# A change to a kernel

A Trainium2 kernel in raw Bass. Each change is traced through the code before it is run; then its result is given, and at the end why.

## The inputs

The reference program's inputs, by name, type and shape:

~~~text
L0_attn_a_u: float32 [1, 2048, 256]
L0_attn_a_W_in: float32 [1288, 256]
L0_attn_a_conv_w: float32 [768, 4]
L0_attn_a_conv_b: float32 [768]
L0_attn_a_dt_bias: float32 [8]
L0_attn_a_A_log: float32 [8]
L0_attn_a_Dp: float32 [8]
L0_attn_a_norm_w: float32 [512]
L0_attn_a_W_out: float32 [256, 512]
L0_attn_b_norm1_w: float32 [256]
L0_attn_b_left_W: float32 [256, 256]
L0_attn_b_left_b: float32 [256]
L0_attn_b_right_W: float32 [256, 256]
L0_attn_b_right_b: float32 [256]
L0_attn_b_conv_w: float32 [4, 256]
L0_attn_b_conv_b: float32 [256]
L0_attn_b_ga_W: float32 [256, 256]
L0_attn_b_ga_b: float32 [256]
L0_attn_b_gx_W: float32 [256, 256]
L0_attn_b_gx_b: float32 [256]
L0_attn_b_a_param: float32 [256]
L0_attn_b_out_W: float32 [256, 256]
L0_attn_b_out_b: float32 [256]
L0_attn_b_norm2_w: float32 [256]
L0_attn_b_up1_W: float32 [256, 768]
L0_attn_b_up1_b: float32 [768]
L0_attn_b_up2_W: float32 [256, 768]
L0_attn_b_up2_b: float32 [768]
L0_attn_b_down_W: float32 [768, 256]
L0_attn_b_down_b: float32 [256]
L0_ffn_router_w: float32 [256, 8]
L0_ffn_gate_w: float32 [8, 256, 512]
L0_ffn_up_w: float32 [8, 256, 512]
L0_ffn_down_w: float32 [8, 512, 256]
~~~

## The kernel

This version passes the check below. Parts that the changes do not touch are left out, as marked.

~~~python
from contextlib import ExitStack
import numpy as np
import concourse.bass as bass
from concourse import mybir
F32 = mybir.dt.float32
I32 = mybir.dt.int32
U32 = mybir.dt.uint32
ALU = mybir.AluOpType
ACT = mybir.ActivationFunctionType
AX = mybir.AxisListType
P = 128
TOKENS, D = 2048, 256
KD = D // P
NT = TOKENS // P
NS = NT // 2
ST = 2 * P
DI, DS, NH, DH, TAPS = 512, 128, 8, 64, 4
KI = DI // P
CB = (DI + 2 * DS) // P
XBC0 = DI
DT0 = DI + CB * P
DPROJ = DT0 + NH
ATANH = (2.000000007877749, 0.6666631593507903, 0.40024853723562315, 0.2796141883332212, 0.28174657270344106)
E, FI = 8, 512
KF = FI // P
F, KU = 768, 768 // P
C_RGLRU = 8.0
MAXT = NT + E + 1
ROOM = NT
MEAN, RSTD, PROB, ID = D, D + 1, D + 2, D + 3
ROW = D + 4
PIECES = 3
START = 2
def after(n):
    return START + (max(n, 0) if isinstance(n, int) else n)
def at(s, per, k=None):
    return after(s * per + (per if k is None else k))
# ... lines 38 to 40 left out
class Memory:
    def __init__(self, nc, ctx):
        self.nc, self.ctx = nc, ctx
    def sb(self, name, shape, dt=F32):
        return self.ctx.enter_context(self.nc.sbuf_tensor(name, shape, dt))
    def banks(self, name):
        return [self.ctx.enter_context(self.nc.psum_tensor(f"{name}{i}", [P, 512], F32)) for i in range(8)]
    def sem(self, name):
        return self.ctx.enter_context(self.nc.semaphore(name))
# ... lines 50 to 70 stand in the diff
def make_constants(m, zeros, zeros_made, cum):
# ... lines 72 to 83 left out
        "part": m.sb("part", [P, 1]),
    }
    ready, filled = m.sem("const_ready"), m.sem("const_filled")
    def fill(g):
# ... lines 88 to 107 left out
                            pattern=[[col, P]], channel_multiplier=row).then_inc(ready, 1)
# ... lines 109 to 114 stand in the diff
    rank_bank = rank_bank or bank
    rows = rows_of or (lambda s: xs)
    sb = m.sb
# ... lines 118 to 124 left out
    xsT, nmr = sb(tag + "xsT", [P, KD, ST]), sb(tag + "nmr", [P, 2])
# ... lines 126 to 134 stand in the diff
    hot_of, pos_of = (
# ... lines 136 to 204 left out
        def step(instruction):
            n[0] += 1
            instruction.then_inc(step_done, 1)
            v.wait_ge(step_done, at(s, NR, n[0]))
# ... lines 209 to 211 left out
        step = stepper(v, s, n)
# ... lines 213 to 224 left out
        step = stepper(v, s, n)
# ... lines 226 to 290 left out
        def step(instruction):
            n[0] += 1
            instruction.then_inc(group_step, 1)
            v.wait_ge(group_step, n[0])
# ... lines 295 to 311 left out
        step(v.tensor_scalar(row, row, float(P), c["part"][:, :], ALU.mult, ALU.add))
# ... lines 313 to 319 left out
def mamba_phase(nc, a, c, w, x, r, slots_in, x_loaded, load_router, load_expert_part, fill_slots, later_loop_sems):
    ident, tri_le, tri_gt, ones = c["ident"], c["tri_le"], c["tri_gt"], c["ones"]
    with ExitStack() as ctx:
        m = Phase(nc, ctx)
        sb, sem = m.sb, m.sem
# ... lines 325 to 329 left out
        conv_w, conv_b = sb("conv_w", [P, CB, TAPS]), sb("conv_b", [P, CB])
        norm_w = sb("norm_w", [P, KI])
        dt_bias, neg_a, d_skip = sb("dt_bias", [P, NH]), sb("neg_a", [P, NH]), sb("d_skip", [P, NH])
# ... lines 333 to 348 left out
        L = [sb(f"L{q}", [P, NH, P]) for q in range(2)]
# ... lines 350 to 357 left out
        win_raw = xc_both[:, :, :, :].rearrange("p q b t -> p (q b t)")[:, 0:11 * D].rearrange("p (r d) -> p r d", d=D)
        wout_raw = L[0][:, :, :].rearrange("p h t -> p (h t)")[:, 0:2 * DI].rearrange("p (r i) -> p r i", i=DI)
        win_loaded = [sem(f"win_loaded{k}") for k in range(3)]
# ... lines 361 to 367 stand in the diff
         mask_done) = (m.loop_sem("a_" + n) for n in (
             "stats_done mv_done veps_done rstd_done xn_done xnT_ps xnT_done xbc_ps xpre_done tap0_done conv_step "
             "halo_done xc_done dt_ps dt_exp_done dt_step sums_ps sums_done less_done grown_done csT_ps csT_done "
# ... lines 371 to 381 left out
        R = router_stage(
# ... lines 383 to 708 left out
        def act_slot_1(act, s):
            n = s + 1
            if s:
# ... lines 712 to 717 stand in the diff
                act_L(act, n, 0)
# ... lines 719 to 740 left out
            v.tensor_reduce(c["part"][:, :], tri_gt[:, :], AX.X, ALU.add).then_inc(part_done, 1)
# ... lines 742 to 765 left out
        def dve_conv(v, s, g, taps=(2, 1, 0)):
# ... lines 767 to 779 left out
            def step(instruction):
                done[0] += 1
                instruction.then_inc(dt_step, 1)
                v.wait_ge(dt_step, at(k, NDT, done[0]))
# ... lines 784 to 847 left out
        def dve_before(v):
# ... lines 849 to 862 left out
# ... lines 863 to 868 stand in the diff
            n, ahead = s + 1, s + 1 < NS
# ... lines 870 to 892 left out
        def dve_slot_1(v, s):
# ... lines 894 to 903 left out
            if n + 1 < NS:
# ... lines 905 to 916 stand in the diff
        def pool_rstd(g_, k):
            t0, t1 = BATCH[k]
            eps, half_neg = (c[n][:, 0:1].to_broadcast([P, t1 - t0]) for n in ("eps", "half_neg"))
            g_.wait_ge(mv_done, after(t1))
            g_.tensor_tensor(veps[:, t0:t1], mv[:, t0:t1, 1], eps, ALU.add).then_inc(veps_done, 1)
            g_.wait_ge(veps_done, after(k + 1))
# ... lines 923 to 1006 left out
        def pool_end(g_):
            R0, R2, R3, R4 = R["pool"]
# ... lines 1009 to 1019 left out
        def sp_csb(sp, g):
            sp.wait_ge(L_done, after(g - 1))
            sp.dma_start(csb[g % 2], c["csd"][head_cols(g), :].rearrange("h t -> (h t)").partition_broadcast(P)).then_inc(
                csb_in[g % 2], 16)
# ... lines 1024 to 1039 stand in the diff
                for t in range(4):
                    sp.wait_ge(x_loaded[t], 16)
                sp.wait_ge(par_loaded, 16 * 6)
                load_expert_part(sp, 1)
                sp_cs_out(sp, 0)
                sp_csb(sp, 0)
                sp_csb(sp, 1)
                fill_slots(sp, 0)
                sp_csb(sp, 2)
                sp_csb(sp, 3)
                load_expert_part(sp, 2)
                sp_cs_out(sp, 1)
                sp_csb(sp, 4)
                sp_csb(sp, 5)
                load_expert_part(sp, 3)
                for g in range(6, NT):
                    sp_csb(sp, g)
                    if g - 5 < NS:
                        fill_slots(sp, g - 5)
                sp.wait_ge(L_done, after(NT))
                load_expert_part(sp, 4)
            @block.tensor
            def _(pe):
                pe.wait_ge(c["ready"], 3)
                pe_setup(pe)
                pe.wait_ge(w["loaded"][0], 16)
                pe_before(pe)
                for s in range(NS):
                    pe_slot(pe, s, 0)
                    pe_slot(pe, s, 1)
# ... lines 1070 to 1083 stand in the diff
                    act_slot_0(act, s)
                    act_slot_1(act, s)
                act_end(act)
            @block.vector
            def _(v):
                v.wait_ge(c["ready"], 3)
                dve_stats(v, 0, 4)
                dve_setup(v)
                dve_before(v)
                for s in range(NS):
                    dve_slot_0(v, s)
                    dve_slot_1(v, s)
                dve_end(v)
            @block.gpsimd
            def _(g_):
                c["fill"](g_)
                pool_before(g_)
                for s in range(NS):
                    pool_slot(g_, s, 0)
                    pool_slot(g_, s, 1)
                pool_end(g_)
    return m
class MoeSems:
    def __init__(self, m, tag):
        self.loop_sems = [m.sem(tag + n) for n in (
# ... lines 1109 to 1115 stand in the diff
        sb = m.sb
# ... lines 1117 to 1123 left out
        waits_passed, waits_passed_g = sems.waits_passed, sems.waits_passed_g
        xin_loaded, xres_loaded, y_stored = sems.xin_loaded, sems.xres_loaded, sems.y_stored
        (picked, picked_again, xs_done, xT_ps, xT_done, gu_ps, sg_done, h_done, hT_ps, hT_done, y_ps,
# ... lines 1127 to 1137 stand in the diff
            return e.value_load(table[0:1, bass.ds(s, 1)], min_val=0, max_val=E - 1)
        def pe_x(pe, s):
            pe.wait_ge(xs_done, after(s + 1))
# ... lines 1141 to 1166 left out
        def act_x(act, s):
            act.wait_ge(xT_ps, after(s + 1))
            act.activation(xT[:, :, :].rearrange("p k t -> p (k t)"), b[0][:, 0:D], ACT.Copy).then_inc(xT_done, 1)
        def act_up(act, s, between=lambda: None):
            act.wait_ge(gu_ps, after(s * 2 + 1))
# ... lines 1172 to 1177 stand in the diff
            v.tensor_scalar(xs[:, :], xin[:, 0:D], xin[:, MEAN:MEAN + 1], xin[:, RSTD:RSTD + 1], ALU.subtract,
                            ALU.mult).then_inc(xs_done, 1)
# ... lines 1180 to 1208 left out
        def pool_load_again(g, s):
            g.wait_ge(y_done, after(s * 2))
            wait_apart(g, waits_passed_g, picked_again, after(s + 1))
            g.indirect_dma_start(xres[:, :], None, slots_in[:, :], bass.IndirectOffsetOnAxis(rows_now[1][:, 0:1], 0)).then_inc(
                xres_loaded, 16)
        def pool_store(g, s):
            wait_apart(g, waits_passed_g, y_done, after(s * 2 + 2))
            g.indirect_dma_start(dst, bass.IndirectOffsetOnAxis(token[:, 0:1], 0), yout[:, :], None).then_inc(y_stored, 16)
        def pool_tile(g, s):
# ... lines 1218 to 1225 stand in the diff
                for s in w["loaded"][1:]:
                    pe.wait_ge(s, 16)
                pe_x(pe, 0)
                tiles(pe, pe_up, pe_down)
            @block.scalar
# ... lines 1231 to 1237 stand in the diff
                dve_pick_again(v, 0)
                dve_x(v, 0)
                tiles(v, dve_up, dve_down)
            @block.gpsimd
            def _(g):
                g.wait_ge(r["scattered"][rows_from], 32 * NS)
                pool_load(g, 0)
                pool_load_again(g, 0)
                pool_load(g, 1)
                g.memset(r["cum"][:, :, :], 0.0)
                early = max(1, -(-len(prepare) // PIECES))
                assert early <= NT
                for s in range(early):
                    pool_tile(g, s)
                    for piece in prepare[s * PIECES:(s + 1) * PIECES]:
                        piece(g)
                with g.Fori(early, load_count(g)) as s:
                    pool_tile(g, s)
                pool_store(g, g.value_load(small_i[0:1, 2:3], min_val=NT - 1, max_val=NT + E - 2))
            @block.sync
            def _(sp):
                stores = sp.value_load(small_i[0:1, 1:2], min_val=16 * NT, max_val=16 * (NT + E - 1))
                wait_apart(sp, waits_passed, y_stored, stores)
                if then:
                    then(sp)
                wait_apart(sp, waits_passed, xres_loaded, stores)
                wait_apart(sp, waits_passed, xin_loaded, stores + 32)
def griffin_weights(m, a):
    w, loads = {}, []
    for name, rows, cols in (("left_W", D, D), ("right_W", D, D), ("ga_W", D, D), ("gx_W", D, D), ("out_W", D, D),
                             ("up1_W", D, F), ("up2_W", D, F), ("down_W", F, D)):
# ... lines 1269 to 1275 stand in the diff
    loads.append((w["g_conv_w"][:, :, :], a["g_conv_w"].rearrange("t (k p) -> p t k", p=P)))
    for name in ("out_b", "down_b"):
        w[name] = m.sb("g_" + name, [P, D])
# ... lines 1279 to 1285 stand in the diff
        g.wait_ge(prepared, 1)
        g.tensor_tensor(w["tap_b"][:, :], w["tap_b"][:, :], w["g_conv_b"][:, :], ALU.add).then_inc(prepared, 1)
# ... lines 1288 to 1304 stand in the diff
            ("stats", [P, 2, 6]), ("mv", [P, 2, 2]), ("rstd", [P, 2, 1]), ("veps", [P, 2, 1])))
# ... lines 1306 to 1309 left out
        rpre, xcv = sb("g_rpre", [P, KD, TAPS - 1 + ST]), sb("g_xcv", [P, KD, ST])
# ... lines 1311 to 1336 stand in the diff
            for t in range(2):
                for k in range(KD):
                    last = pe.transpose(bank[:, k * ST + t * P:k * ST + (t + 1) * P], src[:, t, k * P:(k + 1) * P], ident[:, :])
# ... lines 1340 to 1346 left out
        def pe_A0(pe, s, q):
# ... lines 1348 to 1357 stand in the diff
            pe_features(pe, b[1], "ga_W", xcv).then_inc(S["gate_ps"], 1)
            pe.wait_ge(S["left_done"], at(s, 2))
            pe_features(pe, b[2], "gx_W", xcv).then_inc(S["gate_ps"], 1)
        def pe_out(pe, s, q):
            pe.wait_ge(S["prod_done"], after(s + 1))
# ... lines 1363 to 1380 left out
        def pe_down(pe, s):
# ... lines 1382 to 1387 left out
            last.then_inc(S["down_ps"], 1)
        def pe_body(pe, s, q, ahead, behind):
            R1, R2, R3 = R["pe"]
# ... lines 1391 to 1396 stand in the diff
                R1(pe, s - 1, 1 - q)
            if ahead:
                pe_A2(pe, s + 1, 1 - q)
            if behind:
                R2(pe, s - 1, 1 - q)
            if ahead > 1:
# ... lines 1403 to 1409 stand in the diff
            pe_down(pe, NS - 1)
            for piece in R["pe"]:
                piece(pe, NS - 1, 1)
            pe_group(pe)
        def act_A0(act, s, q):
# ... lines 1415 to 1421 stand in the diff
            act.wait_ge(S["u_done"], after(s))
            for j in range(KD):
                act.activation(rpre[:, j, TAPS - 1:], b[1][:, j * ST:(j + 1) * ST], ACT.Identity,
# ... lines 1425 to 1430 stand in the diff
                act.activation(left[q][:, j, :], b[2][:, j * ST:(j + 1) * ST], ACT.Gelu, bias=w["left_b"][:, j:j + 1]).then_inc(
                    S["left_done"], 1)
        def act_A2(act, s, q):
            act.wait_ge(S["tl_done"], after(2 * s))
            act.wait_ge(S["u_done"], after(s))
# ... lines 1436 to 1440 left out
        def act_A3(act, s, q):
# ... lines 1442 to 1448 left out
        def act_root(act, s, q):
# ... lines 1450 to 1461 left out
        def act_up(act, s, f0):
            for f in range(f0, f0 + KU // 2):
                act.wait_ge(S["up_ps"], at(s, KU, f + 1))
                act.wait_ge(S["m_done"], after(KU * s + f - 2))
                act.activation(gl[f % 3][:, :], up_banks[f % 3][:, 0:ST], ACT.Gelu, bias=w["up1_b"][:, f:f + 1]).then_inc(
                    S["gl_done"], 1)
        def act_body(act, s, q, ahead, behind):
# ... lines 1469 to 1474 stand in the diff
            if ahead:
                act_A2(act, s + 1, 1 - q)
                act_A3(act, s + 1, 1 - q)
            if behind:
                R2(act, s - 1, 1 - q)
            if ahead:
                act_root(act, s + 1, 1 - q)
            if ahead > 1:
# ... lines 1483 to 1517 stand in the diff
                    v.wait_ge(r["x1_in"][n], 16)
            wait_apart(v, passed_v, S["norm_step"], at(s, 6, 0))
# ... lines 1520 to 1536 left out
                v.tensor_scalar(xn[:, t, :], xl[:, t, :], s1[:, t, :], None, ALU.mult).then_inc(S["xn_done"], 1)
# ... lines 1538 to 1547 left out
            v.tensor_copy(rpre[:, :, 0:TAPS - 1], rpre[:, :, ST:ST + TAPS - 1]).then_inc(S["halo_done"], 1)
# ... lines 1549 to 1556 left out
            v.tensor_tensor(a2[:, :, :], a[:, :, :], a[:, :, :], ALU.mult).then_inc(S["a2_done"], 1)
# ... lines 1558 to 1563 left out
            v.tensor_tensor(u[:, :, :], u[:, :, :], tl[:, :, :], ALU.mult).then_inc(S["b_done"], 1)
# ... lines 1565 to 1572 left out
            v.tensor_tensor(prod[q][:, :, :], left[q][:, :, :], u[:, :, :], ALU.mult).then_inc(S["prod_done"], 1)
            v.tensor_copy(carry[:, :], u[:, :, ST - 1]).then_inc(S["carry_done"], 1)
# ... lines 1575 to 1585 left out
                v.tensor_scalar(x1n[:, t, :], x1[:, t, :], s2[:, t:t + 1], None, ALU.mult).then_inc(S["x1n_done"], 1)
        def dve_m(v, s, f0, f1):
            for f in range(f0, f1):
                v.wait_ge(S["gl_done"], at(s, KU, f + 1))
                v.wait_ge(S["down_ps"], after(s))
                v.scalar_tensor_tensor(out=mT[:, f, :], in0=up_banks[f % 3][:, ST:2 * ST], scalar=w["up2_b"][:, f:f + 1],
                                       in1=gl[f % 3][:, :], op0=ALU.add, op1=ALU.mult).then_inc(S["m_done"], 1)
# ... lines 1593 to 1597 left out
        def dve_body(v, s, q, ahead, behind):
# ... lines 1599 to 1614 left out
            if ahead > 1:
                dve_xn(v, s + 2, q)
            if ahead:
# ... lines 1618 to 1627 stand in the diff
            dve_x(v, NS - 1, 1)
            for piece in R["dve"]:
                piece(v, NS - 1, 1)
            dve_group(v)
        def pool_norm(g, s, q):
# ... lines 1633 to 1644 left out
                g.tensor_tensor(out[:, :, :], in0, in1, op).then_inc(S["norm_step"], 1)
        def pool_biases(g, s, q):
# ... lines 1647 to 1651 left out
        def pool_s2(g, s):
            g.wait_ge(S["sq_done"], at(s, 2))
            g.tensor_tensor(mse[:, :], ms[:, :], eps8[:, :], ALU.add).then_inc(S["mse_done"], 1)
            g.wait_ge(S["mse_done"], after(s + 1))
            g.wait_ge(S["x1n_done"], after(2 * s))
            g.tensor_tensor(s2[:, :], mse[:, :], c["half_neg"][:, :], ALU.pow).then_inc(S["s2_done"], 1)
        def pool_xadd(g, s):
            wait_apart(g, passed_g, S["xdb_done"], after(s + 1))
            g.tensor_tensor(xt2(s), xt2(s), x1[:, :, :], ALU.add).then_inc(S["xadd_done"], 1)
# ... lines 1661 to 1679 stand in the diff
            for piece, s in first:
                piece(e, s, s)
            body(e, 0, 0, 2, False)
            with e.Fori(0, NS // 2 - 2) as i:
                body(e, 2 * i + 1, 1, 2, True)
                body(e, 2 * i + 2, 0, 2, True)
# ... lines 1686 to 1705 stand in the diff
                dve_setup(v)
                program(v, (*((piece, s) for s in range(2) for piece in (dve_stats, dve_xl, dve_xn)), (dve_conv, 0), (dve_q, 0),
                            (dve_scan, 0)), dve_body, dve_end)
                v.wait_ge(R["noted"], after(NS))
            @block.gpsimd
# ... lines 1711 to 1717 stand in the diff
          "router": "L0_ffn_router_w", "gate": "L0_ffn_gate_w", "up": "L0_ffn_up_w", "down": "L0_ffn_down_w",
# ... lines 1719 to 1722 left out
def build(nc, a, out):
    with ExitStack() as ctx:
        m = Memory(nc, ctx)
# ... lines 1726 to 1731 stand in the diff
        x_loaded = [m.sem(f"x_loaded{t}") for t in range(4)]
        zeros, zeros_made, slots_filled = m.sb("zeros", [P, ROW]), m.sem("zeros_made"), m.sem("slots_filled")
# ... lines 1734 to 1737 left out
             "down": m.sb("down", [P, E, KF, D]), "loaded": [m.sem(f"experts_loaded{k}") for k in range(5)]}
        slots_in = nc.dram_tensor("slots_in", (E * ROOM * P, ROW), F32).ap()
        x1 = nc.dram_tensor("x1", (TOKENS, D), F32).ap()
# ... lines 1741 to 1752 left out
        def load_router(sp):
            sp.dma_start(w["router"][:, :, :], a["router"].rearrange("(k p) e -> p k e", p=P)).then_inc(w["loaded"][0], 16)
        moe_sems = {tag: MoeSems(m, tag) for tag in ("f1_", "f2_")}
        mamba = mamba_phase(nc, a, c, w, x, r, slots_in, x_loaded, load_router, load_expert_part, fill_slots,
                            [s for sems in moe_sems.values() for s in sems.loop_sems])
        gw, loads = griffin_weights(m, a)
        griffin_loaded = m.sem("griffin_loaded")
        def load_griffin(dst, src):
            def piece(g):
                g.dma_start(dst, src, allow_slow_non_contiguous=True).then_inc(griffin_loaded, 16)
            return piece
        def load_x1(sp, s0, s1):
# ... lines 1765 to 1775 stand in the diff
# ... lines 1776 to 1788 left out
~~~

## The check

Each version is built for the chip and then run in the instruction-level simulator with its race detector on. The run must end, and the outputs must be finite and agree with the reference within bounds. A version can fail by a data race, a semaphore race, a deadlock, NaN or inf, wrong values, a read of memory that it has not written, or a refusal by the build. The simulator fills memory that was never written with NaN and refuses most reads of bytes that still belong to an earlier tile. The race detector takes semaphore waits and drains, with what follows from them, as order. Queue order serves between TensorE's matmuls and transposes, except in the row-tile case below; on another engine it does not order a compute instruction's write after an earlier compute instruction's read, whatever the distance. It also counts as data races, when nothing orders them, two engines on one PSUM bank and 32-partition quadrant, reads included; two matmuls from different row tiles of one tiling mode into one bank and quadrant; and two Pool instructions in which different Q7 cores both read or both write the same 16 partitions, the cores being counted from each operand's start partition. A wait on an engine's compute instruction covers its earlier compute instructions. Most reads of SBUF or PSUM bytes last written under another tensor's name are refused, padding included.

## Change 1, to the kernel above

~~~diff
--- before.py
+++ after.py
@@ -50,21 +50,27 @@
 class Phase(Memory):
     def __init__(self, nc, ctx):
         super().__init__(nc, ctx)
-        self.sems, self.loop_sems = [], []
+        self.sems, self.loop_sems, self.reserved = [], [], {}
     def sem(self, name):
         self.sems.append(super().sem(name))
         return self.sems[-1]
     def loop_sem(self, name):
+        if name in self.reserved:
+            return self.reserved.pop(name)
         self.loop_sems.append(self.sem(name))
         return self.loop_sems[-1]
-    def start_loop_sems(self, more=()):
+    def start_loop_sems(self, first_loads, more=()):
         loop_sems = [*self.loop_sems, *more]
         with self.nc.Block() as block:
             for n, on in enumerate((block.sync, block.scalar, block.vector, block.tensor)):
                 def _(e, n=n):
+                    if n < 2:
+                        first_loads[n](e)
                     for s in loop_sems[n::4]:
                         e.sem_inc(s, START)
                 on(_)
+    def reserve(self, names):
+        self.reserved = {n: self.loop_sem(n) for n in names}
     def clear(self, e):
         for s in self.sems:
             e.sem_clear(s)
@@ -109,6 +115,14 @@
         g.wait_ge(ready, 3)
     c["fill"], c["ready"] = fill, ready
     return c
+ROUTER_STEPS = (
+    "stats_done mv_done veps_done rstd_done xs_done xsT_ps xsT_done logit_ps er_done step_done rank_ps cum_done "
+    "noted scatter_seen nmr_done logits_out").split()
+GRIFFIN_STEPS = (
+    "stats_done mv_done norm_step xl_done xn_done xlb_done xdb_done xnT_ps xnT_done lr_ps left_done rpre_done "
+    "tap0_done conv_step halo_done gate_ps gates_done a_done tl_done a2_done q_done root_done u_done b_done "
+    "scan_done carry_done prod_done out_ps x1_done sq_done mse_done s2_done x1n_done xadd_done x1nT_ps x1nT_done "
+    "up_ps gl_done m_done down_ps x_done").split()
 def router_stage(m, c, w, x, r, slots_in, tag, bank, x_wait, pe_wait_x, pe_wait_rank,
                  rank_bank=None, rows_of=None, rows_free=None, direct=False):
     ident, tri_le, ones = c["ident"], c["tri_le"], c["ones"]
@@ -126,9 +140,7 @@
     er, sig, eq, hot, place = (sb(tag + n, [P, 2, E]) for n in "er sig eq hot place".split())
     best, pos, pos_i = sb(tag + "best", [P, 2]), sb(tag + "pos", [P, 2]), sb(tag + "pos_i", [P, 2], U32)
     (stats_done, mv_done, veps_done, rstd_done, xs_done, xsT_ps, xsT_done, logit_ps, er_done, step_done, rank_ps,
-     cum_done, noted, scatter_seen, nmr_done, logits_out) = (m.loop_sem(tag + n) for n in (
-         "stats_done mv_done veps_done rstd_done xs_done xsT_ps xsT_done logit_ps er_done step_done rank_ps "
-         "cum_done noted scatter_seen nmr_done logits_out").split())
+     cum_done, noted, scatter_seen, nmr_done, logits_out) = (m.loop_sem(tag + n) for n in ROUTER_STEPS)
     passed_v, passed_g, scattered = m.sem(tag + "passed_v"), m.sem(tag + "passed_g"), r["scattered"][tag]
     NR, HOT, PLACE = 11, 7, 8
     top_of = lambda s, q: whole(s, q)[:, :, PROB]
@@ -361,7 +373,7 @@
         win_ps, win_done = sem("win_ps"), sem("win_done")
         wout_loaded, wout_ps, wout_done = sem("wout_loaded"), sem("wout_ps"), sem("wout_done")
         par_loaded, par_done, waits_passed = sem("par_loaded"), sem("par_done"), sem("waits_passed")
-        part_done = sem("part_done")
+        part_done, soft_loaded, soft_step, soft_exp = (sem(n) for n in "part_done soft_loaded soft_step soft_exp".split())
         cs_out, csb_in = sem("cs_out"), [sem(f"csb_in{q}") for q in range(2)]
         (stats_done, mv_done, veps_done, rstd_done, xn_done, xnT_ps, xnT_done, xbc_ps, xpre_done, tap0_done, conv_step,
          halo_done, xc_done, dt_ps, dt_exp_done, dt_step, sums_ps, sums_done, less_done, grown_done, csT_ps, csT_done,
@@ -712,6 +724,8 @@
                 R["act_er"](act, s - 1)
             else:
                 act_dt(act, 1)
+                act.wait_ge(soft_step, 1)
+                act.activation(r["soft"][:, 2, :], r["soft"][:, 1, :], ACT.Exp).then_inc(soft_exp, 1)
             if s == 1:
                 act_grow(act, 1)
             if n < NS:
@@ -863,6 +877,7 @@
             dve_xn(v, 5)
             dve_xn(v, 6)
             dve_xn(v, 7)
+            dve_soft(v, 0)
             dve_M(v, 0, 0)
             dve_conv(v, 1, 0)
         def dve_slot_0(v, s):
@@ -905,12 +920,37 @@
                 dve_conv(v, n + 1, 0)
             if s:
                 R["dve"][2](v, s - 1)
+        def dve_soft(v, part):
+            n = [part]
+            def step(instruction):
+                n[0] += 1
+                instruction.then_inc(soft_step, 1)
+                v.wait_ge(soft_step, n[0])
+            vv, nv, e, den, r_, z, z2, p = (r["a_param"][:, :], *(r["soft"][:, i, :] for i in range(1, 8)))
+            if not part:
+                v.wait_ge(soft_loaded, 16)
+                step(v.scalar_tensor_tensor(out=nv, in0=vv, scalar=-1.0, in1=vv, op0=ALU.mult, op1=ALU.min))
+                return
+            v.wait_ge(soft_exp, 1)
+            step(v.tensor_scalar(den, e, 2.0, None, ALU.add))
+            step(v.reciprocal(r_, den))
+            step(v.tensor_tensor(z, e, r_, ALU.mult))
+            step(v.tensor_tensor(z2, z, z, ALU.mult))
+            step(v.tensor_scalar(p, z2, ATANH[4], ATANH[3], ALU.mult, ALU.add))
+            step(v.scalar_tensor_tensor(out=p, in0=p, scalar=0.0, in1=z2, op0=ALU.add, op1=ALU.mult))
+            step(v.scalar_tensor_tensor(out=p, in0=p, scalar=ATANH[2], in1=z2, op0=ALU.add, op1=ALU.mult))
+            step(v.scalar_tensor_tensor(out=p, in0=p, scalar=ATANH[1], in1=z2, op0=ALU.add, op1=ALU.mult))
+            step(v.scalar_tensor_tensor(out=p, in0=p, scalar=ATANH[0], in1=z, op0=ALU.add, op1=ALU.mult))
+            step(v.scalar_tensor_tensor(out=p, in0=vv, scalar=0.0, in1=p, op0=ALU.max, op1=ALU.add))
+            step(v.tensor_scalar(r["sp4"][:, :], p, -C_RGLRU / 2, None, ALU.mult))
+            step(v.tensor_scalar(r["sp4n"][:, :], p, C_RGLRU / 2, None, ALU.mult))
         def dve_end(v):
             R0, _, R2, R3 = R["dve"]
             dve_x(v, NS - 1, 1)
             R0(v, NS - 1)
             R3(v, NS - 2)
             R["dve_shift"](v, NS - 1)
+            dve_soft(v, 1)
             for piece in (R2, R3):
                 piece(v, NS - 1)
             dve_group(v)
@@ -1024,16 +1064,28 @@
         def load_x(q, t):
             q.dma_start(x[:, 4 * t:4 * t + 4, :], a["u"][0, 4 * t * P:(4 * t + 4) * P, :].rearrange(
                 "(r p) d -> p r d", p=P)).then_inc(x_loaded[t], 16)
-        m.start_loop_sems(later_loop_sems)
+        def sync_loads(sp):
+            for g, (r0, r1) in ((1, (4, 8)), (2, (8, 10)), (0, (0, 4))):
+                sp.dma_start(win_raw[:, r0:r1, :],
+                             a["W_in"][r0 * P:r1 * P, :].rearrange("(r p) d -> p r d", p=P)).then_inc(win_loaded[g], 16)
+            sp.dma_start(win_raw[0:NH, 10, :], a["W_in"][DT0:DPROJ, :]).then_inc(win_loaded[2], 16)
+            sp.dma_start(wout_raw, a["W_out"].rearrange("(r p) i -> p r i", p=P)).then_inc(wout_loaded, 16)
+            load_router(sp)
+            sp.dma_start(r["a_param"][:, :], a["a_param"].rearrange("(k p) -> p k", p=P), allow_slow_non_contiguous=True).then_inc(
+                soft_loaded, 16)
+        def scalar_loads(act):
+            load_x(act, 0)
+            act.dma_start(conv_w[:, :, :], a["conv_w"].rearrange("(r p) w -> p r w", p=P)).then_inc(par_loaded, 16)
+            for dst, src in ((conv_b, "conv_b"), (norm_w, "norm_w")):
+                act.dma_start(dst[:, :], a[src].rearrange("(r p) -> p r", p=P), allow_slow_non_contiguous=True).then_inc(par_loaded, 16)
+            for dst, src in ((dt_bias, "dt_bias"), (neg_a, "A_log"), (d_skip, "Dp")):
+                act.dma_start(dst[:, :], a[src].partition_broadcast(P)).then_inc(par_loaded, 16)
+            for t in range(1, 4):
+                load_x(act, t)
+        m.start_loop_sems((sync_loads, scalar_loads), later_loop_sems)
         with nc.Block() as block:
             @block.sync
             def _(sp):
-                for g, (r0, r1) in ((1, (4, 8)), (2, (8, 10)), (0, (0, 4))):
-                    sp.dma_start(win_raw[:, r0:r1, :],
-                                 a["W_in"][r0 * P:r1 * P, :].rearrange("(r p) d -> p r d", p=P)).then_inc(win_loaded[g], 16)
-                sp.dma_start(win_raw[0:NH, 10, :], a["W_in"][DT0:DPROJ, :]).then_inc(win_loaded[2], 16)
-                sp.dma_start(wout_raw, a["W_out"].rearrange("(r p) i -> p r i", p=P)).then_inc(wout_loaded, 16)
-                load_router(sp)
                 for k in range(3):
                     sp.wait_ge(win_loaded[k], 16 * (1 + (k == 2)))
                 sp.wait_ge(wout_loaded, 16)
@@ -1070,14 +1122,6 @@
                 pe_end(pe)
             @block.scalar
             def _(act):
-                load_x(act, 0)
-                act.dma_start(conv_w[:, :, :], a["conv_w"].rearrange("(r p) w -> p r w", p=P)).then_inc(par_loaded, 16)
-                for dst, src in ((conv_b, "conv_b"), (norm_w, "norm_w")):
-                    act.dma_start(dst[:, :], a[src].rearrange("(r p) -> p r", p=P), allow_slow_non_contiguous=True).then_inc(par_loaded, 16)
-                for dst, src in ((dt_bias, "dt_bias"), (neg_a, "A_log"), (d_skip, "Dp")):
-                    act.dma_start(dst[:, :], a[src].partition_broadcast(P)).then_inc(par_loaded, 16)
-                for t in range(1, 4):
-                    load_x(act, t)
                 act_setup(act)
                 act_before(act)
                 for s in range(NS):
@@ -1109,7 +1153,7 @@
             "picked picked_again xs_done xT_ps xT_done gu_ps sg_done h_done hT_ps hT_done y_ps y_done").split()]
         self.xin_loaded, self.xres_loaded, self.y_stored = (m.sem(tag + n) for n in "xin_loaded xres_loaded y_stored".split())
         self.waits_passed, self.waits_passed_g = (m.sem(tag + n) for n in "waits_passed waits_passed_g".split())
-def moe_phase(nc, c, w, slots_in, dst, r, rows_from, tag, sems, prepare=(), then=None):
+def moe_phase(nc, c, w, slots_in, dst, r, rows_from, tag, sems, prepare=(), scales=(), then=None):
     ident = c["ident"]
     with ExitStack() as ctx:
         m = Phase(nc, ctx)
@@ -1127,11 +1171,12 @@
          y_done) = sems.loop_sems
         def load_count(e):
             return e.value_load(small_i[0:1, 0:1], min_val=NT, max_val=NT + E - 1)
-        def tiles(e, up, down):
+        def tiles(e, up, down, fixed=2):
             up(e, 0)
-            up(e, 1, lambda: down(e, 0))
+            for s in range(1, fixed):
+                up(e, s, lambda: down(e, s - 1))
             count = load_count(e)
-            with e.Fori(2, count) as s:
+            with e.Fori(fixed, count) as s:
                 up(e, s, lambda: down(e, s - 1))
             down(e, e.value_load(small_i[0:1, 2:3], min_val=NT - 1, max_val=NT + E - 2))
         def expert_of(e, s):
@@ -1172,6 +1217,8 @@
             act.wait_ge(h_done, after(s))
             act.activation(sg[:, :], b[1][:, :], ACT.Silu).then_inc(sg_done, 1)
             act_x(act, s + 1)
+            if isinstance(s, int) and 0 <= s - (NT - len(scales)) < len(scales):
+                scales[s - (NT - len(scales))](act)
         def dve_x(v, s):
             v.wait_ge(xin_loaded, s * 16 + 16)
             v.wait_ge(xT_ps, after(s))
@@ -1218,8 +1265,8 @@
             pool_load(g, s + 2)
             if isinstance(s, int) and not s:
                 return
+            pool_load_again(g, s)
             pool_store(g, s - 1)
-            pool_load_again(g, s)
         with nc.Block() as block:
             @block.tensor
             def _(pe):
@@ -1231,7 +1278,7 @@
             def _(act):
                 act.activation(sg[:, 0:1], c["eps"][:, 0:1], ACT.Silu)
                 act_x(act, 0)
-                tiles(act, act_up, lambda *_: None)
+                tiles(act, act_up, lambda *_: None, NT if scales else 2)
             @block.vector
             def _(v):
                 dve_pick(v, 0)
@@ -1269,7 +1316,7 @@
         w[name] = m.sb("g_" + name, [P, rows // P, cols])
         loads.append((w[name][:, :, :], a[name].rearrange("(k p) f -> p k f", p=P)))
     for name, n in (("norm1_w", KD), ("left_b", KD), ("right_b", KD), ("g_conv_b", KD), ("ga_b", KD), ("gx_b", KD),
-                    ("a_param", KD), ("norm2_w", KD), ("up1_b", KU), ("up2_b", KU)):
+                    ("norm2_w", KD), ("up1_b", KU), ("up2_b", KU)):
         w[name] = m.sb("g_" + name, [P, n])
         loads.append((w[name][:, :], a[name].rearrange("(k p) -> p k", p=P)))
     w["g_conv_w"] = m.sb("g_conv_w", [P, TAPS, KD])
@@ -1279,7 +1326,7 @@
         loads.append((w[name][:, :], a[name].partition_broadcast(P)))
     w["tap_b"] = m.sb("g_tap_b", [P, KD])
     return w, loads
-def prepare_griffin_weights(w, n_loads, loaded, prepared):
+def prepare_griffin_weights(w, n_loads, loaded, prepared, scaled):
     def taps(g):
         g.wait_ge(loaded, 16 * n_loads)
         g.tensor_tensor(w["tap_b"][:, :], w["g_conv_w"][:, TAPS - 1, :], w["right_b"][:, :], ALU.mult).then_inc(prepared, 1)
@@ -1288,17 +1335,17 @@
         for name in ("ga_b", "gx_b"):
             g.tensor_scalar(w[name][:, :], w[name][:, :], 0.5, None, ALU.mult).then_inc(prepared, 1)
     def scale(name, norm, k):
-        def piece(g):
-            g.tensor_scalar(w[name][:, k, :], w[name][:, k, :], w[norm][:, k:k + 1], None, ALU.mult).then_inc(prepared, 1)
+        def piece(act):
+            act.wait_ge(loaded, 16 * n_loads)
+            act.activation(w[name][:, k, :], w[name][:, k, :], ACT.Copy, scale=w[norm][:, k:k + 1]).then_inc(scaled, 1)
         return piece
-    def end(g):
-        g.wait_ge(prepared, 4 + 4 * KD)
-    return [taps, *(scale(name, norm, k) for name, norm in (
-        ("left_W", "norm1_w"), ("right_W", "norm1_w"), ("up1_W", "norm2_w"), ("up2_W", "norm2_w")) for k in range(KD)), end]
-def griffin_phase(nc, c, w, experts, x, r, slots_in, load_x1):
+    return [taps], [scale(name, norm, k) for name, norm in (
+        ("left_W", "norm1_w"), ("right_W", "norm1_w"), ("up1_W", "norm2_w"), ("up2_W", "norm2_w")) for k in range(KD)]
+GRIFFIN_SEMS = [*("g_" + n for n in GRIFFIN_STEPS), *("rg_" + n for n in ROUTER_STEPS)]
+def griffin_phase(nc, m, c, w, experts, x, r, slots_in, load_x1):
     ident = c["ident"]
     with ExitStack() as ctx:
-        m = Phase(nc, ctx)
+        m.ctx = ctx
         sb, sem, loop_sem = m.sb, m.sem, m.loop_sem
         b = m.banks("gb")
         stats, mv, rstd, veps = (sb("g_" + n, s) for n, s in (
@@ -1311,26 +1358,21 @@
         tr, ti, a, tl, a2, u = (sb("g_" + n, [P, KD, ST]) for n in "tr ti a tl a2 u".split())
         carry = sb("g_carry", [P, KD])
         prod = [sb(f"g_prod{q}", [P, KD, ST]) for q in range(2)]
-        sp4, sp4n, soft = sb("g_sp4", [P, KD]), sb("g_sp4n", [P, KD]), sb("g_soft", [P, 8, KD])
+        sp4, sp4n = r["sp4"], r["sp4n"]
         x1, x1n, x1nT = sb("g_x1", [P, 2, D]), sb("g_x1n", [P, 2, D]), sb("g_x1nT", [P, KD, ST])
         ms, mse, s2 = sb("g_ms", [P, 2]), sb("g_mse", [P, 2]), sb("g_s2", [P, 2])
         sq = sb("g_sq", [P, 2, D], mybir.dt.bfloat16)
         gl = [sb(f"g_gl{j}", [P, ST]) for j in range(3)]
         up_banks = (b[4], b[6], b[7])
         mT = sb("g_mT", [P, KU, ST])
-        names = ("stats_done mv_done norm_step xl_done xn_done xlb_done xdb_done xnT_ps xnT_done lr_ps left_done "
-                 "rpre_done tap0_done conv_step halo_done gate_ps gates_done a_done tl_done a2_done q_done root_done "
-                 "u_done b_done scan_done carry_done prod_done out_ps x1_done sq_done mse_done s2_done x1n_done "
-                 "xadd_done x1nT_ps x1nT_done up_ps gl_done m_done down_ps x_done").split()
-        S = {n: loop_sem("g_" + n) for n in names}
+        S = {n: loop_sem("g_" + n) for n in GRIFFIN_STEPS}
         R = router_stage(m, c, experts, x, r, slots_in, "rg_", b[5],
                          x_wait=lambda v, s: v.wait_ge(S["x_done"], after(s + 1)),
                          pe_wait_x=lambda pe, s: None,
                          pe_wait_rank=lambda pe, s: None, rank_bank=b[0])
         pe_group, dve_group = group_stage(m, c, r, R, "rg_", b[3],
                                           lambda pe: pe.wait_ge(S["x_done"], after(NS)))
-        setup, exp_done, eps_made, passed_v, passed_g = (sem("g_" + n) for n in "setup exp_done eps_made passed_v passed_g".split())
-        N_SETUP = 13
+        eps_made, passed_v, passed_g = (sem("g_" + n) for n in "eps_made passed_v passed_g".split())
         xt2 = lambda s: x[:, bass.ds(2 * s, 2), :]
         row2 = lambda ap: ap.unsqueeze(1).to_broadcast([P, 2, D])
         def pe_transposes(pe, bank, src, done):
@@ -1348,10 +1390,13 @@
             pe.wait_ge(S["xn_done"], at(s, 2))
             pe.wait_ge(R["ranks_read"], R["ranks_read_after"](s - 3))
             pe_transposes(pe, b[0], xn, S["xnT_ps"])
-        def pe_A1(pe, s, q):
+        def pe_right(pe, s, q):
             pe.wait_ge(S["xnT_done"], after(s + 1))
             pe.wait_ge(S["gates_done"], after(4 * s))
             pe_features(pe, b[1], "right_W", xnT).then_inc(S["lr_ps"], 1)
+        def pe_left(pe, s, q):
+            pe.wait_ge(S["xnT_done"], after(s + 1))
+            pe.wait_ge(S["gates_done"], after(4 * s))
             pe_features(pe, b[2], "left_W", xnT).then_inc(S["lr_ps"], 1)
         def pe_A2(pe, s, q):
             pe.wait_ge(S["conv_step"], at(s, 6))
@@ -1391,6 +1436,8 @@
             pe_out(pe, s, q)
             if behind:
                 pe_down(pe, s - 1)
+            if ahead:
+                pe_left(pe, s + 1, 1 - q)
             pe_x1T(pe, s)
             pe_up(pe, s, 0)
             if behind:
@@ -1403,7 +1450,7 @@
                 pe_A0(pe, s + 2, q)
             pe_up(pe, s, KU // 2)
             if ahead > 1:
-                pe_A1(pe, s + 2, q)
+                pe_right(pe, s + 2, q)
             if behind:
                 R3(pe, s - 1, 1 - q)
         def pe_end(pe):
@@ -1415,7 +1462,7 @@
             act.wait_ge(S["xnT_ps"], after(s + 1))
             act.wait_ge(S["lr_ps"], after(2 * s))
             act.activation(xnT[:, :, :].rearrange("p k t -> p (k t)"), b[0][:, :], ACT.Copy).then_inc(S["xnT_done"], 1)
-        def act_A1(act, s, q):
+        def act_right(act, s, q):
             act.wait_ge(S["lr_ps"], at(s, 2, 1))
             act.wait_ge(S["halo_done"], after(s + 1))
             act.wait_ge(S["gate_ps"], after(2 * s))
@@ -1425,6 +1472,7 @@
                                bias=w["right_b"][:, j:j + 1]).then_inc(S["rpre_done"], 1)
                 act.activation(xcv[:, j, :], b[1][:, j * ST:(j + 1) * ST], ACT.Identity,
                                scale=w["g_conv_w"][:, TAPS - 1, j:j + 1], bias=w["tap_b"][:, j:j + 1]).then_inc(S["tap0_done"], 1)
+        def act_left(act, s, q):
             act.wait_ge(S["lr_ps"], at(s, 2, 2))
             act.wait_ge(S["prod_done"], after(s - 1))
             for j in range(KD):
@@ -1469,6 +1517,8 @@
             R1, R2 = R["act"]
             act_sq(act, s)
             act_x1T(act, s)
+            if ahead:
+                act_left(act, s + 1, 1 - q)
             act_up(act, s, 0)
             if behind:
                 R1(act, s - 1, 1 - q)
@@ -1483,35 +1533,13 @@
                 act_A0(act, s + 2, q)
             act_up(act, s, KU // 2)
             if ahead > 1:
-                act_A1(act, s + 2, q)
+                act_right(act, s + 2, q)
         def act_end(act):
             for piece in R["act"]:
                 piece(act, NS - 1, 1)
         def dve_setup(v):
-            n = [0]
-            def step(instruction):
-                n[0] += 1
-                instruction.then_inc(setup, 1)
-                v.wait_ge(setup, n[0])
             v.memset(carry[:, :], 0.0).then_inc(S["carry_done"], 1)
             v.memset(rpre[:, :, 0:TAPS - 1], 0.0).then_inc(S["halo_done"], 1)
-            vv, nv, e, den, r, z, z2, p = (soft[:, i, :] for i in range(8))
-            vv = w["a_param"][:, :]
-            step(v.scalar_tensor_tensor(out=nv, in0=vv, scalar=-1.0, in1=vv, op0=ALU.mult, op1=ALU.min))
-            v.wait_ge(exp_done, 1)
-            step(v.tensor_scalar(den, e, 2.0, None, ALU.add))
-            step(v.reciprocal(r, den))
-            step(v.tensor_tensor(z, e, r, ALU.mult))
-            step(v.tensor_tensor(z2, z, z, ALU.mult))
-            step(v.tensor_scalar(p, z2, ATANH[4], ATANH[3], ALU.mult, ALU.add))
-            step(v.scalar_tensor_tensor(out=p, in0=p, scalar=0.0, in1=z2, op0=ALU.add, op1=ALU.mult))
-            step(v.scalar_tensor_tensor(out=p, in0=p, scalar=ATANH[2], in1=z2, op0=ALU.add, op1=ALU.mult))
-            step(v.scalar_tensor_tensor(out=p, in0=p, scalar=ATANH[1], in1=z2, op0=ALU.add, op1=ALU.mult))
-            step(v.scalar_tensor_tensor(out=p, in0=p, scalar=ATANH[0], in1=z, op0=ALU.add, op1=ALU.mult))
-            step(v.scalar_tensor_tensor(out=p, in0=vv, scalar=0.0, in1=p, op0=ALU.max, op1=ALU.add))
-            step(v.tensor_scalar(sp4[:, :], p, -C_RGLRU / 2, None, ALU.mult))
-            step(v.tensor_scalar(sp4n[:, :], p, C_RGLRU / 2, None, ALU.mult))
-            assert n[0] == N_SETUP, n[0]
         def dve_stats(v, s, q):
             if isinstance(s, int) and s < 3:
                 for n in range(s, s + 1 if s < 2 else NS):
@@ -1618,10 +1646,9 @@
                 dve_q(v, s + 1, 1 - q)
             if behind:
                 R2(v, s - 1, 1 - q)
-            dve_m(v, s, 3, 5)
             if ahead:
                 dve_scan(v, s + 1, 1 - q)
-            dve_m(v, s, 5, 6)
+            dve_m(v, s, 3, 6)
             if behind:
                 R3(v, s - 1, 1 - q)
         def dve_end(v):
@@ -1661,19 +1688,22 @@
         def pool_body(g, s, q, ahead, behind):
             R0, R2, R3, R4 = R["pool"]
             pool_s2(g, s)
+            if behind and not (isinstance(s, int) and s < 2):
+                R4(g, s - 2, q)
             if ahead > 1:
                 pool_norm(g, s + 2, q)
             pool_xadd(g, s)
             if behind:
                 R0(g, s - 1, 1 - q)
             if ahead > 1:
+                g.wait_ge(S["xn_done"], at(s + 2, 2))
                 pool_biases(g, s + 2, q)
             if behind:
                 R2(g, s - 1, 1 - q)
                 R3(g, s - 1, 1 - q)
                 R["pool_scatter"](g, s - 1, 1 - q)
-                R4(g, s - 1, 1 - q)
         def pool_end(g):
+            R["pool"][3](g, NS - 2, 0)
             for piece in (*R["pool"][:3], R["pool_scatter"]):
                 piece(g, NS - 1, 1)
         def program(e, first, body, end):
@@ -1686,20 +1716,17 @@
             for s in range(NS - 3, NS):
                 body(e, s, s % 2, min(2, NS - 1 - s), True)
             end(e)
-        m.start_loop_sems()
         with nc.Block() as block:
             @block.sync
             def _(sp):
                 load_x1(sp, 2, NS)
             @block.tensor
             def _(pe):
-                program(pe, ((pe_A0, 0), (pe_A1, 0), (pe_A0, 1), (pe_A2, 0), (pe_A1, 1)), pe_body, pe_end)
+                program(pe, ((pe_A0, 0), (pe_right, 0), (pe_left, 0), (pe_A0, 1), (pe_A2, 0), (pe_right, 1)), pe_body, pe_end)
             @block.scalar
             def _(act):
-                act.wait_ge(setup, 1)
-                act.activation(soft[:, 2, :], soft[:, 1, :], ACT.Exp).then_inc(exp_done, 1)
-                act.wait_ge(setup, N_SETUP)
-                program(act, ((act_A0, 0), (act_A1, 0), (act_A0, 1), (act_A2, 0), (act_A3, 0), (act_root, 0), (act_A1, 1)), act_body,
+                program(act, ((act_A0, 0), (act_right, 0), (act_left, 0), (act_A0, 1), (act_A2, 0), (act_A3, 0), (act_root, 0),
+                              (act_right, 1)), act_body,
                         act_end)
             @block.vector
             def _(v):
@@ -1711,7 +1738,7 @@
             def _(g):
                 g.memset(eps8[:, :], 1e-8).then_inc(eps_made, 1)
                 g.wait_ge(eps_made, 1)
-                program(g, ((pool_norm, 0), (pool_biases, 0), (pool_norm, 1), (pool_biases, 1)), pool_body, pool_end)
+                program(g, ((pool_norm, 0), (pool_norm, 1), (pool_biases, 0), (pool_biases, 1)), pool_body, pool_end)
 _PARTS = {"u": "L0_attn_a_u", "W_in": "L0_attn_a_W_in", "conv_w": "L0_attn_a_conv_w", "conv_b": "L0_attn_a_conv_b",
           "dt_bias": "L0_attn_a_dt_bias", "A_log": "L0_attn_a_A_log", "Dp": "L0_attn_a_Dp",
           "norm_w": "L0_attn_a_norm_w", "W_out": "L0_attn_a_W_out",
@@ -1726,6 +1753,8 @@
         r = {"x": m.sb("x", [P, NT, ROW]), "onehot": m.sb("onehot", [P, NT, E]), "pos": m.sb("pos", [P, NT]),
              "cum": m.sb("cum", [P, 2, E]), "need": m.sb("need", [P, E]), "ends": m.sb("ends", [P, E]),
              "table": m.sb("table", [1, MAXT], I32), "rows": m.sb("rows", [P, MAXT], U32), "small_i": m.sb("small_i", [1, 3], I32),
+             "a_param": m.sb("a_param", [P, KD]), "soft": m.sb("soft", [P, 8, KD]), "sp4": m.sb("sp4", [P, KD]),
+             "sp4n": m.sb("sp4n", [P, KD]),
              "scattered": {tag: m.sem(tag + "scattered") for tag in ("ra_", "rg_")},
              "x1_in": [m.sem(f"x1_in{s}") for s in range(NS)]}
         x = r["x"][:, :, 0:D]
@@ -1765,11 +1794,16 @@
             for s in range(s0, s1):
                 sp.dma_start(x[:, 2 * s:2 * s + 2, :], x1[s * ST:(s + 1) * ST, :].rearrange("(r p) d -> p r d", p=P)).then_inc(
                     r["x1_in"][s], 16)
+        griffin = Phase(nc, ctx)
+        griffin.reserve(GRIFFIN_SEMS)
+        def start_griffin(g):
+            for s in griffin.loop_sems:
+                g.sem_inc(s, START)
         griffin_prepared = m.sem("griffin_prepared")
-        pieces = [*(load_griffin(dst, src) for dst, src in loads), mamba.clear,
-                  *prepare_griffin_weights(gw, len(loads), griffin_loaded, griffin_prepared)]
-        moe_phase(nc, c, w, slots_in, x1[:, :], r, "ra_", "f1_", moe_sems["f1_"], prepare=pieces, then=lambda sp: load_x1(sp, 0, 2))
-        griffin_phase(nc, c, gw, w, x, r, slots_in, load_x1)
+        taps, scales = prepare_griffin_weights(gw, len(loads), griffin_loaded, griffin_prepared, m.sem("griffin_scaled"))
+        pieces = [*(load_griffin(dst, src) for dst, src in loads), mamba.clear, start_griffin, *taps]
+        moe_phase(nc, c, w, slots_in, x1[:, :], r, "ra_", "f1_", moe_sems["f1_"], prepare=pieces, scales=scales, then=lambda sp: load_x1(sp, 0, 2))
+        griffin_phase(nc, griffin, c, gw, w, x, r, slots_in, load_x1)
         moe_phase(nc, c, w, slots_in, out[0, :, :], r, "rg_", "f2_", moe_sems["f2_"])
 def kernel(**inputs):
     import numpy as _np
~~~

### Trace

1. The hunks in order.
 - `Phase` gets `reserved`, `reserve` and a `loop_sem` that pops reserved names. `start_loop_sems` issues loads on sync and scalar before its increments.
 - `ROUTER_STEPS` and `GRIFFIN_STEPS` become module lists.
 - Mamba gets `soft_loaded`, `soft_step`, `soft_exp` and `dve_soft`. Its first DMAs move into the start block.
 - `moe_phase` takes `scales`. ACT unrolls `NT` tiles. `pool_load_again` moves ahead of `pool_store`.
 - Griffin weights: `a_param` leaves the loads, the 8 scalings go to ACT with `griffin_scaled`, and `end` goes.
 - Griffin: semaphores are reserved early and started by Pool. A1 splits into right (b[1]) and left (b[2]). The softplus setup goes. `dve_m` 3 to 6 follows the scan. `R4` moves to the next body, and `pool_biases` waits on `xn_done`.
 - `build`: new `r` buffers `a_param`, `soft`, `sp4`, `sp4n`, and `start_griffin`.

2. Reservation. `reserve` runs `self.loop_sem(n)` while `reserved` is still `{}`, so 41 + 16 semaphores are made and listed. Later `loop_sem("g_" + n)` and `loop_sem("rg_" + n)` pop exactly those names. `start_griffin` adds `START` to each after `mamba.clear` on the same Pool stream, so a reused mamba number is cleared before it is started. `group_step` waits on a bare `n[0]`, so it needs no start. Closed for the printed names.

3. Piece timing. Loads are 8 + 9 + 1 + 2 = 20, so there are 23 pieces and `early` = 8. `mamba.clear` is piece 20, in tile 6; `start_griffin` and `taps` fall in tile 7. Could an ACT increment of `scaled` precede the clear? The first scaling runs in `act_up` for s = 8, after `act_x(act, 9)`, which needs the load issued by `pool_load(g, s + 2)` at Pool tile 7, after tile 6's clear. Closed by that chain.

4. Scales. `act.wait_ge(loaded, 16 * n_loads)` is 320, met once Pool's tile 6 has issued all loads. Pool does not need ACT's tile 8 for that, so no cycle. The operand is an SBUF [P,1] scale on a Copy, and the Trainium skill's ScalarE page takes scale as an immediate or a per-partition pointer. ACT loops from 16 to `count`, and `count` is at least `NT`. `act_up` does not call the lambda over `s`; where it is called, it is called inside the same trip. `griffin_scaled` is never waited on, and `prepared` loses its last wait with `end`. PE's reads of the scaled weights and ACT's reads of `ga_b` therefore rest on the end of the block. The block's closing code is not printed; this stays a smaller risk.

5. Softplus. `a_param` is loaded under `soft_loaded`, and DVE waits 16. `nv` is `soft[:, 1]` with step 1. ACT in slot 1 of s = 0 waits `soft_step` 1 and writes `soft[:, 2]`. DVE at the end waits `soft_exp` 1, then steps 2 to 13, each with its own wait, so `sp4` and `sp4n` are complete before mamba's DVE block ends. The ACT wait needs only `dve_before`, which does not need slot 1. Closed by `v.wait_ge(soft_step, n[0])`.

6. Moved first loads. Their buffers are mamba's own, `r`'s and `w["router"]`, and their semaphores are plain ones waited on later. The start block held only increments before, so no earlier write loses an order. Growth is 2 + 16 + 2 + 2 words per partition.

7. MoE Pool order. `pool_load_again(s)` waits `y_done` after(2s); `pool_store(s - 1)` waits after(2(s-1)+2), the same value. The load overwrites `xres` only after tile s-1's result is complete. Whether DVE's `token` update waits for the store is left out.

8. Left and right. PE order is right(s+1) in body s-1, left(s+1) in body s, then right(s+2). So `lr_ps` still runs right, left: for s = 1 the values are START+3 and START+4. `xnT` is one buffer: `act_A0(s+2)` waits `lr_ps` after(2(s+2)), which includes left(s+1). Bank b[2]: left(s+1) waits all 4(s+1) gate reads, and gx(s+1) waits `left_done`. The last trips are body 6, left(7), and body 7, none. ACT `act_left` comes after `act_x1T`, and PE reaches left before `pe_x1T`. No cycle.

9. `dve_m` moved. `act_up` for f = 5 waits `m_done` 6s+3, given by f = 0 to 2. The scan needs `act_root(s+1)`, which ACT runs before the second half of up. `act_right(s+2)` needs `u_done` from `dve_q(s+1)`, which keeps its place. Closed by `act.wait_ge(S["m_done"], after(KU * s + f - 2))`.

10. `pool_biases`. The new `g.wait_ge(S["xn_done"], at(s + 2, 2))` follows `pool_norm(s+2)` and R0, which feed DVE's `dve_xn(s+2)`. DVE's R2(s-1) comes after `dve_xn`, so Pool's later R2 is not visibly needed before it. The lines of DVE's body before that are left out.

11. `R4`. Before, `R4(g, s - 1, 1 - q)` closed bodies 1 to 7: arguments 0 to 6. Now the line is `if behind and not (isinstance(s, int) and s < 2): R4(g, s - 2, q)`. How is body 1 reached? Ahead of the loop `program` peels only body 0, with `behind` False. `with e.Fori(0, NS // 2 - 2) as i` then calls `body(e, 2 * i + 1, 1, 2, True)`. There s is a register expression, so `isinstance(s, int)` is false and the guard does not exclude it. At i = 0, s = 1 and the call is R4 with -1. At s = 2 it is R4(0), at s = 4 R4(2), at s = 7 R4(5), and `pool_end` adds R4(6). That is eight calls, -1 to 6, against seven.

12. What does the extra call do? R4's body is left out. The names suggest it follows the scatter: `scatter_seen` is a counted loop semaphore, and `pool_end` runs pieces only up to `[:3]` for the last s. A pure wait at -1 would be met at once and harmless. A counted piece gives one signal before any scatter has been seen. With that, body s has, after its own `R4`, s signals where only s-1 scatters were confirmed. A DVE wait for scatter k would then pass on the signal for scatter k-1, and a small reused buffer such as `pos_i`, [P, 2], could be rewritten while the scatter DMA still reads its offsets. The DMA page ties a DMA's completion only to its full semaphore count.

13. Weighing. The one miscount visible in print is R4 at -1 in the first loop trip; its effect depends on unseen lines, most naturally an early reuse signal and so a data race around the scatter. Second come the unwaited `prepared` and `scaled`, also a race if the block end does not drain. The other places close. The forecast is a data race, with a real chance that R4 at -1 is inert.

Verdict before the run: it fails with a data race (chance of passing: 42 in 100).

### Result

The version passed the check.

## Why change 1 passed

A near version failed with a semaphore race:

~~~text
SemaphoreRace: DVE (I-2172) waits for semaphore $175 a_stats_done >= 3, which can be met by SP (I-59) (incremented it to 2), DVE (I-2167) (incremented it to 3) and also by DVE (I-2167) (incremented it to 3), DVE (I-2168) (incremented it to 4), DVE (I-2169) (incremented it to 5), DVE (I-2170) (incremented it to 6): on hardware the wait may pass after either.
~~~

From that version to this one (the hunks that bear on the fault; 7 others are left out):

~~~diff
--- before.py
+++ after.py
@@ -51,14 +51,25 @@
     def __init__(self, nc, ctx):
         super().__init__(nc, ctx)
-        self.sems, self.loop_sems = [], []
+        self.sems, self.loop_sems, self.reserved = [], [], {}
     def sem(self, name):
         self.sems.append(super().sem(name))
         return self.sems[-1]
     def loop_sem(self, name):
+        if name in self.reserved:
+            return self.reserved.pop(name)
         self.loop_sems.append(self.sem(name))
         return self.loop_sems[-1]
-    def start_loop_sems(self, e, n, more=()):
-        for s in [*self.loop_sems, *more][n::4]:
-            e.sem_inc(s, START)
+    def start_loop_sems(self, first_loads, more=()):
+        loop_sems = [*self.loop_sems, *more]
+        with self.nc.Block() as block:
+            for n, on in enumerate((block.sync, block.scalar, block.vector, block.tensor)):
+                def _(e, n=n):
+                    if n < 2:
+                        first_loads[n](e)
+                    for s in loop_sems[n::4]:
+                        e.sem_inc(s, START)
+                on(_)
+    def reserve(self, names):
+        self.reserved = {n: self.loop_sem(n) for n in names}
     def clear(self, e):
         for s in self.sems:
@@ -1048,17 +1065,26 @@
             q.dma_start(x[:, 4 * t:4 * t + 4, :], a["u"][0, 4 * t * P:(4 * t + 4) * P, :].rearrange(
                 "(r p) d -> p r d", p=P)).then_inc(x_loaded[t], 16)
-        start = lambda e, n: m.start_loop_sems(e, n, later_loop_sems)
+        def sync_loads(sp):
+            for g, (r0, r1) in ((1, (4, 8)), (2, (8, 10)), (0, (0, 4))):
+                sp.dma_start(win_raw[:, r0:r1, :],
+                             a["W_in"][r0 * P:r1 * P, :].rearrange("(r p) d -> p r d", p=P)).then_inc(win_loaded[g], 16)
+            sp.dma_start(win_raw[0:NH, 10, :], a["W_in"][DT0:DPROJ, :]).then_inc(win_loaded[2], 16)
+            sp.dma_start(wout_raw, a["W_out"].rearrange("(r p) i -> p r i", p=P)).then_inc(wout_loaded, 16)
+            load_router(sp)
+            sp.dma_start(r["a_param"][:, :], a["a_param"].rearrange("(k p) -> p k", p=P), allow_slow_non_contiguous=True).then_inc(
+                soft_loaded, 16)
+        def scalar_loads(act):
+            load_x(act, 0)
+            act.dma_start(conv_w[:, :, :], a["conv_w"].rearrange("(r p) w -> p r w", p=P)).then_inc(par_loaded, 16)
+            for dst, src in ((conv_b, "conv_b"), (norm_w, "norm_w")):
+                act.dma_start(dst[:, :], a[src].rearrange("(r p) -> p r", p=P), allow_slow_non_contiguous=True).then_inc(par_loaded, 16)
+            for dst, src in ((dt_bias, "dt_bias"), (neg_a, "A_log"), (d_skip, "Dp")):
+                act.dma_start(dst[:, :], a[src].partition_broadcast(P)).then_inc(par_loaded, 16)
+            for t in range(1, 4):
+                load_x(act, t)
+        m.start_loop_sems((sync_loads, scalar_loads), later_loop_sems)
         with nc.Block() as block:
             @block.sync
             def _(sp):
-                for g, (r0, r1) in ((1, (4, 8)), (2, (8, 10)), (0, (0, 4))):
-                    sp.dma_start(win_raw[:, r0:r1, :],
-                                 a["W_in"][r0 * P:r1 * P, :].rearrange("(r p) d -> p r d", p=P)).then_inc(win_loaded[g], 16)
-                sp.dma_start(win_raw[0:NH, 10, :], a["W_in"][DT0:DPROJ, :]).then_inc(win_loaded[2], 16)
-                sp.dma_start(wout_raw, a["W_out"].rearrange("(r p) i -> p r i", p=P)).then_inc(wout_loaded, 16)
-                load_router(sp)
-                sp.dma_start(r["a_param"][:, :], a["a_param"].rearrange("(k p) -> p k", p=P), allow_slow_non_contiguous=True).then_inc(
-                    soft_loaded, 16)
-                start(sp, 0)
                 for k in range(3):
                     sp.wait_ge(win_loaded[k], 16 * (1 + (k == 2)))
@@ -1115,5 +1131,4 @@
             @block.vector
             def _(v):
-                start(v, 3)
                 v.wait_ge(c["ready"], 3)
                 dve_stats(v, 0, 4)
@@ -1709,12 +1721,9 @@
             def _(sp):
                 load_x1(sp, 2, NS)
-                m.start_loop_sems(sp, 0)
             @block.tensor
             def _(pe):
-                m.start_loop_sems(pe, 2)
                 program(pe, ((pe_A0, 0), (pe_right, 0), (pe_left, 0), (pe_A0, 1), (pe_A2, 0), (pe_right, 1)), pe_body, pe_end)
             @block.scalar
             def _(act):
-                m.start_loop_sems(act, 1)
                 program(act, ((act_A0, 0), (act_right, 0), (act_left, 0), (act_A0, 1), (act_A2, 0), (act_A3, 0), (act_root, 0),
                               (act_right, 1)), act_body,
@@ -1787,9 +1795,14 @@
                 sp.dma_start(x[:, 2 * s:2 * s + 2, :], x1[s * ST:(s + 1) * ST, :].rearrange("(r p) d -> p r d", p=P)).then_inc(
                     r["x1_in"][s], 16)
+        griffin = Phase(nc, ctx)
+        griffin.reserve(GRIFFIN_SEMS)
+        def start_griffin(g):
+            for s in griffin.loop_sems:
+                g.sem_inc(s, START)
         griffin_prepared = m.sem("griffin_prepared")
         taps, scales = prepare_griffin_weights(gw, len(loads), griffin_loaded, griffin_prepared, m.sem("griffin_scaled"))
-        pieces = [*(load_griffin(dst, src) for dst, src in loads), mamba.clear, *taps]
+        pieces = [*(load_griffin(dst, src) for dst, src in loads), mamba.clear, start_griffin, *taps]
         moe_phase(nc, c, w, slots_in, x1[:, :], r, "ra_", "f1_", moe_sems["f1_"], prepare=pieces, scales=scales, then=lambda sp: load_x1(sp, 0, 2))
-        griffin_phase(nc, c, gw, w, x, r, slots_in, load_x1)
+        griffin_phase(nc, griffin, c, gw, w, x, r, slots_in, load_x1)
         moe_phase(nc, c, w, slots_in, out[0, :, :], r, "rg_", "f2_", moe_sems["f2_"])
 def kernel(**inputs):
~~~

The riskiest place is where `START` is added to the loop semaphores. Every wait written with `after` or `at` assumes it is already in: `after(n)` is `START + n`, so the first wait on `a_stats_done` asks for 3.

In the passing version `start_loop_sems` opens its own `with self.nc.Block() as block:`. The first loads and all the `e.sem_inc(s, START)` stand there, and `m.start_loop_sems((sync_loads, scalar_loads), later_loop_sems)` precedes the block that holds `dve_stats(v, 0, 4)`.

The near version ran `start(sp, 0)` inside the working block, after SP's loads. `a_stats_done` is the first loop semaphore, so SP's slice `[n::4]` with n = 0 starts it. Vector waited only for other things and then for 3. SP's 2 plus one DVE increment reaches 3, but so do DVE's own increments (I-2167 to I-2170) if SP is late. The message names exactly this choice.

The rule comes from the message: a wait must not be reachable by a different set of increments that lacks one of those it counts. That the block's end supplies the order follows from the two runs. Griffin is kept right in the same way: `start_griffin` runs on Pool inside the MoE block, before Griffin's block, where the near version had `m.start_loop_sems(sp, 0)`.

On a chip. No chip run of this version is shown, and a pass in the simulator leaves that open.

The trace in hindsight. Step 12 went wrong. From `R4(g, s - 2, q)` at s = 1 it guessed that `pos_i` could be rewritten while the scatter DMA still reads its offsets, and step 13 turned that guess into a data race. The count of step 11, eight calls from -1 to 6, is right, but no printed line makes the extra call harmful.

Step 6 passed the real risk. It noted that the start block "held only increments before" and never asked what orders those increments before Vector's wait for 3; `with self.nc.Block() as block:` answers it. Step 2 likewise ordered `start_griffin` after `mamba.clear`, but not before Griffin's waits.

The second fault named, that nothing waits for `griffin_scaled` or for the last increments of `prepared` (`taps` still waits for its first), stands in the passing version. Those writes are issued in the MoE block, and the pass shows that they are ordered before Griffin's reads.

To carry over. When a change moves loads or start values of semaphores between blocks, check for each wait on a pre-started semaphore, if other increments (the waiter's own included) could reach its value without the start, that the start is ordered before it, by a block's end or a wait.
